# Per-head decay exponents: three row-group matmuls on replicated operand tiles, with the causal mask moved from PSUM accumulation into a clamp on the scalar engine

A Trainium2 kernel in raw Bass, reviewed for correctness before it was run.

## The reference

~~~python
import numpy as np
import jax
import jax.numpy as jnp
def _softmax(x, axis=-1):
    return jax.nn.softmax(x, axis=axis)
def _gelu(x):
    return jax.nn.gelu(x, approximate=True)
def _silu(x):
    return jax.nn.silu(x)
def _sigmoid(x):
    return jax.nn.sigmoid(x)
def _layernorm(x, axis=-1, eps=1e-05):
    m = jnp.mean(x, axis=axis, keepdims=True)
    v = jnp.var(x, axis=axis, keepdims=True)
    return (x - m) / jnp.sqrt(v + eps)
def _scatter_add(tgt, idx, src, axis=0):
    return tgt.at[idx].add(src)
def _segment_sum(src, seg, n):
    return jax.ops.segment_sum(src, seg, n)
kernel_name = 'mk_recurrent_d1_jaxref_r8_e1f749'
def setup_inputs(seed: int=0):
    np.random.seed(seed)
    _w = jnp.asarray
    def _L0_attn_setup():
        import jax, jax.numpy as jnp
        import numpy as np
        H_SIZE = 512
        NH = 128
        HD = 64
        SS = 128
        K = 4
        NG = 8
        CHUNK = 128
        INTER = NH * HD
        CONV_DIM = INTER + 2 * NG * SS
        PROJ = INTER + CONV_DIM + NH
        DT_MIN, DT_MAX = (0.001, 100.0)
        EPS = 1e-05
        GROUP = INTER // NG
        def _ssd(x, Bm, Cm, D, dt, dt_bias):
            Bsz, S, H, P = x.shape
            N = Bm.shape[-1]
            A = -jnp.arange(1, H + 1, dtype=jnp.float32)
            dt = jnp.clip(jax.nn.softplus(dt + dt_bias), DT_MIN, DT_MAX)
            rep = H // Bm.shape[2]
            Bh = jnp.repeat(Bm, rep, axis=2)
            Ch = jnp.repeat(Cm, rep, axis=2)
            nc, L = (S // CHUNK, CHUNK)
            xc = x.reshape(Bsz, nc, L, H, P)
            dtc = dt.reshape(Bsz, nc, L, H)
            Bc = Bh.reshape(Bsz, nc, L, H, N)
            Cc = Ch.reshape(Bsz, nc, L, H, N)
            dA = jnp.swapaxes(dtc, 2, 3) * A[None, None, :, None]
            cs = jnp.cumsum(dA, axis=-1)
            seg = cs[..., :, None] - cs[..., None, :]
            tri = jnp.tril(jnp.ones((L, L), dtype=bool))
            Lmat = jnp.where(tri, jnp.exp(seg), 0.0)
            xdt = xc * dtc[..., None]
            scores = jnp.einsum('bclhn,bcshn->bchls', Cc, Bc) * Lmat
            Ydiag = jnp.einsum('bchls,bcshp->bclhp', scores, xdt)
            decay_states = jnp.exp(cs[..., -1:] - cs)
            states = jnp.einsum('bclhn,bchl,bclhp->bchpn', Bc, decay_states, xdt)
            chunk_decay = jnp.exp(cs[..., -1])
            def step(carry, inp):
                st, cd = inp
                new = carry * cd[:, :, None, None] + st
                return (new, carry)
            st_seq = jnp.moveaxis(states, 1, 0)
            cd_seq = jnp.moveaxis(chunk_decay, 1, 0)
            init = jnp.zeros_like(st_seq[0])
            _, prev = jax.lax.scan(step, init, (st_seq, cd_seq))
            prev = jnp.moveaxis(prev, 0, 1)
            Yoff = jnp.einsum('bclhn,bchpn,bchl->bclhp', Cc, prev, jnp.exp(cs))
            Y = (Ydiag + Yoff).reshape(Bsz, S, H, P) + x * D[None, None, :, None]
            return Y
        key = jax.random.key(seed)
        ks = jax.random.split(key, 5)
        s = 0.02
        return {'hidden_states': jax.random.normal(ks[0], (1, 256, H_SIZE), jnp.float32), 'in_proj_w': jax.random.normal(ks[1], (PROJ, H_SIZE), jnp.float32) * s, 'conv_w': jax.random.normal(ks[2], (CONV_DIM, 1, K), jnp.float32) * 0.1, 'conv_b': jnp.zeros((CONV_DIM,), jnp.float32), 'dt_bias': jnp.ones((NH,), jnp.float32), 'D': jnp.ones((NH,), jnp.float32), 'norm_w': jnp.ones((INTER,), jnp.float32), 'out_proj_w': jax.random.normal(ks[3], (H_SIZE, INTER), jnp.float32) * s}
    _L0_attn_in = _L0_attn_setup()
    def _L0_ffn_setup():
        import jax, jax.numpy as jnp
        import numpy as np
        NUM_EXPERTS = 16
        TOP_K = 2
        INTER = 56
        key = jax.random.key(seed)
        k1, k2, k3, k4, k5 = jax.random.split(key, 5)
        B, S, H = (4, 256, 512)
        scale = 0.02
        return {'hid': jax.random.normal(k1, (B, S, H), dtype=jnp.float32), 'gate_w': jax.random.normal(k2, (NUM_EXPERTS, H), dtype=jnp.float32) * scale, 'u': jax.random.normal(k3, (NUM_EXPERTS * INTER, H), dtype=jnp.float32) * scale, 'g': jax.random.normal(k4, (NUM_EXPERTS * INTER, H), dtype=jnp.float32) * scale, 'd': jax.random.normal(k5, (H, NUM_EXPERTS * INTER), dtype=jnp.float32) * scale}
    _L0_ffn_in = _L0_ffn_setup()
    _d = {'L0_attn_hidden_states': _L0_attn_in['hidden_states'], 'L0_attn_in_proj_w': _L0_attn_in['in_proj_w'], 'L0_attn_conv_w': _L0_attn_in['conv_w'], 'L0_attn_conv_b': _L0_attn_in['conv_b'], 'L0_attn_dt_bias': _L0_attn_in['dt_bias'], 'L0_attn_D': _L0_attn_in['D'], 'L0_attn_norm_w': _L0_attn_in['norm_w'], 'L0_attn_out_proj_w': _L0_attn_in['out_proj_w'], 'L0_ffn_gate_w': _L0_ffn_in['gate_w'], 'L0_ffn_u': _L0_ffn_in['u'], 'L0_ffn_g': _L0_ffn_in['g'], 'L0_ffn_d': _L0_ffn_in['d']}
    _x0 = _d['L0_attn_hidden_states']
    _d['L0_attn_hidden_states'] = jax.random.normal(jax.random.fold_in(jax.random.key(seed), 1), (4, 256, 512), dtype=_x0.dtype)
    del _x0
    return _d
def reference(L0_attn_hidden_states, L0_attn_in_proj_w, L0_attn_conv_w, L0_attn_conv_b, L0_attn_dt_bias, L0_attn_D, L0_attn_norm_w, L0_attn_out_proj_w, L0_ffn_gate_w, L0_ffn_u, L0_ffn_g, L0_ffn_d):
    def _L0_attn_ref(hidden_states, in_proj_w, conv_w, conv_b, dt_bias, D, norm_w, out_proj_w):
        import jax, jax.numpy as jnp
        import numpy as np
        H_SIZE = 512
        NH = 128
        HD = 64
        SS = 128
        K = 4
        NG = 8
        CHUNK = 128
        INTER = NH * HD
        CONV_DIM = INTER + 2 * NG * SS
        PROJ = INTER + CONV_DIM + NH
        DT_MIN, DT_MAX = (0.001, 100.0)
        EPS = 1e-05
        GROUP = INTER // NG
        def _ssd(x, Bm, Cm, D, dt, dt_bias):
            Bsz, S, H, P = x.shape
            N = Bm.shape[-1]
            A = -jnp.arange(1, H + 1, dtype=jnp.float32)
            dt = jnp.clip(jax.nn.softplus(dt + dt_bias), DT_MIN, DT_MAX)
            rep = H // Bm.shape[2]
            Bh = jnp.repeat(Bm, rep, axis=2)
            Ch = jnp.repeat(Cm, rep, axis=2)
            nc, L = (S // CHUNK, CHUNK)
            xc = x.reshape(Bsz, nc, L, H, P)
            dtc = dt.reshape(Bsz, nc, L, H)
            Bc = Bh.reshape(Bsz, nc, L, H, N)
            Cc = Ch.reshape(Bsz, nc, L, H, N)
            dA = jnp.swapaxes(dtc, 2, 3) * A[None, None, :, None]
            cs = jnp.cumsum(dA, axis=-1)
            seg = cs[..., :, None] - cs[..., None, :]
            tri = jnp.tril(jnp.ones((L, L), dtype=bool))
            Lmat = jnp.where(tri, jnp.exp(seg), 0.0)
            xdt = xc * dtc[..., None]
            scores = jnp.einsum('bclhn,bcshn->bchls', Cc, Bc) * Lmat
            Ydiag = jnp.einsum('bchls,bcshp->bclhp', scores, xdt)
            decay_states = jnp.exp(cs[..., -1:] - cs)
            states = jnp.einsum('bclhn,bchl,bclhp->bchpn', Bc, decay_states, xdt)
            chunk_decay = jnp.exp(cs[..., -1])
            def step(carry, inp):
                st, cd = inp
                new = carry * cd[:, :, None, None] + st
                return (new, carry)
            st_seq = jnp.moveaxis(states, 1, 0)
            cd_seq = jnp.moveaxis(chunk_decay, 1, 0)
            init = jnp.zeros_like(st_seq[0])
            _, prev = jax.lax.scan(step, init, (st_seq, cd_seq))
            prev = jnp.moveaxis(prev, 0, 1)
            Yoff = jnp.einsum('bclhn,bchpn,bchl->bclhp', Cc, prev, jnp.exp(cs))
            Y = (Ydiag + Yoff).reshape(Bsz, S, H, P) + x * D[None, None, :, None]
            return Y
        Bsz, S, _ = hidden_states.shape
        proj = hidden_states @ in_proj_w.T
        gate, xBC, dt = jnp.split(proj, [INTER, INTER + CONV_DIM], axis=-1)
        xBC_t = jnp.swapaxes(xBC, 1, 2)
        conv = jax.lax.conv_general_dilated(xBC_t, conv_w, window_strides=(1,), padding=[(K - 1, 0)], feature_group_count=CONV_DIM)
        conv = conv + conv_b[None, :, None]
        xBC = jax.nn.silu(jnp.swapaxes(conv, 1, 2))
        x, Bm, Cm = jnp.split(xBC, [INTER, INTER + NG * SS], axis=-1)
        y = _ssd(x.reshape(Bsz, S, NH, HD), Bm.reshape(Bsz, S, NG, SS), Cm.reshape(Bsz, S, NG, SS), D, dt, dt_bias)
        y = y.reshape(Bsz, S, INTER)
        yg = y * jax.nn.silu(gate)
        yg_g = yg.reshape(Bsz, S, NG, GROUP)
        rstd = jax.lax.rsqrt(jnp.mean(jnp.square(yg_g), axis=-1, keepdims=True) + EPS)
        out = (yg_g * rstd).reshape(Bsz, S, INTER) * norm_w
        return out @ out_proj_w.T
    def _L0_ffn_ref(hid, gate_w, u, g, d):
        import jax, jax.numpy as jnp
        import numpy as np
        NUM_EXPERTS = 16
        TOP_K = 2
        INTER = 56
        B, S, H = hid.shape
        x = hid.reshape(-1, H)
        bs = x.shape[0]
        logits = x @ gate_w.T
        probs = jax.nn.softmax(logits.astype(jnp.float32), axis=-1)
        vals, idx = jax.lax.top_k(probs, TOP_K)
        vals = vals / jnp.sum(vals, axis=-1, keepdims=True)
        rows = jnp.arange(bs)[:, None]
        w = jnp.zeros((bs, NUM_EXPERTS), dtype=jnp.float32).at[rows, idx].set(vals)
        w = w.astype(x.dtype)
        gate_out = (x @ g.T).reshape(bs, NUM_EXPERTS, INTER)
        up_out = (x @ u.T).reshape(bs, NUM_EXPERTS, INTER)
        h = jax.nn.silu(gate_out) * up_out
        d_r = d.reshape(H, NUM_EXPERTS, INTER)
        out = jnp.einsum('bei,hei,be->bh', h, d_r, w)
        return out.reshape(B, S, H)
    x = L0_attn_hidden_states
    xn = _layernorm(x, axis=-1)
    s = _L0_attn_ref(xn, L0_attn_in_proj_w, L0_attn_conv_w, L0_attn_conv_b, L0_attn_dt_bias, L0_attn_D, L0_attn_norm_w, L0_attn_out_proj_w)
    g = _silu(_L0_ffn_ref(xn, L0_ffn_gate_w, L0_ffn_u, L0_ffn_g, L0_ffn_d))
    x = x + s * g
    return x
_drawn_inputs = setup_inputs
def setup_inputs(seed=0):
    import zlib
    import numpy as np
    out = dict(_drawn_inputs(seed))
    spreads = {'L0_attn_conv_b': (0.0, 0.8),
     'L0_attn_dt_bias': (1.0, 0.6),
     'L0_attn_D': (1.0, 0.6),
     'L0_attn_norm_w': (1.0, 0.6)}
    factors = {'L0_attn_in_proj_w': 5.207,
     'L0_attn_conv_w': 7.682,
     'L0_attn_out_proj_w': 5.16,
     'L0_ffn_gate_w': 5.572,
     'L0_ffn_u': 5.185,
     'L0_ffn_g': 5.27,
     'L0_ffn_d': 5.155}
    for name, (base, spread) in spreads.items():
        noise = np.random.default_rng([zlib.crc32(name.encode()), seed]).standard_normal(out[name].shape)
        drawn = base * np.exp(spread * noise) if base else spread * noise
        out[name] = jnp.asarray(drawn.astype(out[name].dtype))
    for name, factor in factors.items():
        out[name] = (out[name] * factor).astype(out[name].dtype)
    return out
~~~

## The kernel before

This version passed the check below.

Parts that the change does not touch are left out, as marked.

~~~python
from contextlib import ExitStack
import numpy as np
import concourse.bass as bass
from concourse import mybir
ALU = mybir.AluOpType
ACT = mybir.ActivationFunctionType
F32 = mybir.dt.float32
F32R = mybir.dt.float32r
U32 = mybir.dt.uint32
P = 128
T = 1024
H = 512
KT = H // P
NH, HD = 128, 64
G = 8
GH = NH // G
NTT = T // P
NX = 10
NGP = 8
NOP = 8
GROUP_PIECES = NX + NGP + NOP
NE, FI = 16, 56
NF = NE * FI // P
NCP = NX * 5
EPS = 1e-5
STG = 4
WXS = 3
PHASE1 = [[("x", 0, m) for m in range(3, NX)], [("x", 1, m) for m in range(3, NX)]]
GATE_PIECES = [("g", 0, i) for i in range(NGP)]
OUT_PIECES = [("o", 0, i) for i in range(NOP)]
SEQ = []
for _i, _x in enumerate(PHASE1[0]):
    SEQ += [_x, GATE_PIECES[_i]]
SEQ += [GATE_PIECES[7]]
SEQ += OUT_PIECES + [("x", 1, m) for m in range(3)]
SEQ += PHASE1[1]
SEQ += [("x", 2, m) for m in range(3)]
POS = {p: i for i, p in enumerate(SEQ)}
NPIECE = len(SEQ)
assert NPIECE % STG == 0
DTV = 4 + 2 * G
INIT = 12
AHEAD = 3
C_ID, C_TRI, C_NGT, C_A, C_IOTA, C_RC, CW = 0, 128, 512, 640, 768, 784, 784 + 1024
def constants():
    c = np.zeros((P, CW), np.float32)
    i = np.arange(P)
    le = (i[:, None] <= i[None, :]).astype(np.float32)
    c[:, C_ID:C_ID + P] = np.eye(P)
    c[:, C_TRI:C_TRI + 3 * P] = np.concatenate([le, np.ones((P, P)), le], 1)
    c[:, C_NGT:C_NGT + P] = -(i[:, None] > i[None, :]).astype(np.float32)
    c[:, C_A:C_A + NH] = -(np.arange(NH) + 1)
    c[:, C_IOTA:C_IOTA + NE] = np.arange(NE)
    rc = np.zeros((P, 2, 4, P), np.float32)
# ... lines 55 to 58 left out
    return c
def selector():
    return (np.arange(NE)[:, None] == np.arange(NE * FI)[None, :] // FI).astype(np.float32)
def build(nc, hid, wstream, wdt, cparams, nweight, dtb, dvec, rw, consts, sel, out):
    with ExitStack() as ctx:
        def sb(name, shape, dt=F32):
            return ctx.enter_context(nc.sbuf_tensor(name, shape, dt))
        def psum(name, shape):
            return ctx.enter_context(nc.psum_tensor(name, shape, F32))
        def sem(name):
            return ctx.enter_context(nc.semaphore(name))
        cs_rows = nc.dram_tensor("cs_rows", [2, NTT, NH, P], F32).ap()
        cs_cols = nc.dram_tensor("cs_cols", [4, 2, NH, 3, P], F32).ap()
        dt_scr = nc.dram_tensor("dt_scr", [P, G, 2, P], F32).ap()
        xT_hi = sb("xT_hi", [P, KT, T], F32R)
        xT_lo = sb("xT_lo", [P, KT, T], F32R)
        stg = sb("stg", [P, STG, H])
        wx_hi = sb("wx_hi", [P, WXS, KT, P], F32R)
        wx_lo = sb("wx_lo", [P, WXS, KT, P], F32R)
        wg_hi = sb("wg_hi", [P, 2, KT, H], F32R)
        wg_lo = sb("wg_lo", [P, 2, KT, H], F32R)
        wo_hi = sb("wo_hi", [P, NOP, H], F32R)
        wo_lo = sb("wo_lo", [P, NOP, H], F32R)
        acc = sb("acc", [P, NTT, H])
        xdt = sb("xdt", [P, 4, GH * HD])
        bc = sb("bc", [P, 2, H])
        gm = sb("gm", [P, 2, 3, P])
        decay = sb("decay", [P, 2, 3, 4, P])
        rowt = [sb(f"rowt{i}", [NE, 2, 4, P], F32R) for i in range(2)]
        colt = [sb(f"colt{i}", [10, 3, P], F32R) for i in range(2)]
        conv = sb("conv", [P, 3, H])
        th = sb("th", [P, 2, H])
        xc = sb("xc", [P, 2, H])
        yg = sb("yg", [P, 2, 2, GH * HD])
        yT_hi = sb("yT_hi", [P, NOP, P], F32R)
        yT_lo = sb("yT_lo", [P, NOP, P], F32R)
        cst = sb("cst", [P, C_A])
        dtg = sb("dtg", [P, 2, NTT, GH])
        cpar = sb("cpar", [P, NCP])
        cps = sb("cps", [P, NX, 5])
        nwt = sb("nwt", [P, NOP])
        junk = sb("junk", [P, H], mybir.dt.bfloat16)
        ssq = sb("ssq", [P, 2, 2, 2])
        msq = sb("msq", [P, 2, 2])
        rstd = sb("rstd", [P, 2, 2])
        mhalf = sb("mhalf", [P, NTT])
        st6 = sb("st6", [P, NTT, 6])
        mv2 = sb("mv2", [P, NTT, 2])
        ident_b = sb("ident_b", [P, P], mybir.dt.bfloat16)
        mask_b = sb("mask_b", [P, P], mybir.dt.bfloat16)
        ident = cst[:, C_ID:C_ID + P]
        tri3 = cst[:, C_TRI:C_TRI + 3 * P]
        ngt = cst[:, C_NGT:C_NGT + P]
        pj = [psum(f"pj{i}", [P, H]) for i in range(2)]
        seg = psum("seg", [P, 3, H])
        xbank = [pj[0][:, :], pj[1][:, :], seg[:, 2, :]]
        gbank = [pj[1][:, :], pj[0][:, :]]
        yb = psum("yb", [P, H])
        tb = psum("tb", [P, H])
        ob = psum("ob", [P, H])
        fbank = [[pj[0][:, :], pj[1][:, :]], [seg[:, 0, :], seg[:, 1, :]]]
        tbank = [tb[:, :], yb[:, :], ob[:, :]]
        names = """consts tail pw xn_st xn_v xn_p xn xn_T xT_hi xT_lo wdt_hi wdt_lo pdt dt_raw dt_T z sp_a sp_e sp_l dtv dt_scr cs_p
            cs_hi cs_lo scr init hi lo cpar cps nw dtload pj tap conv tanh silu xt xdt bc_prod gm
            segs exp w y xD u sg yg sq ms rstd yT yhi ylo o acc frl rt_q rt_c rt_p rt_e rt_d rt_x rt_s rt_T
            rt_hi rt_lo selr fp fth fa fhi flo fo fot fr outs xre""".split()
        S = {n: sem("s_" + n) for n in names}
        s_load = [sem(f"s_load{i}") for i in range(STG)]
        s_hid = [sem(f"s_hid{i}") for i in range(NTT)]
        s_rc = [sem(f"s_rc{i}") for i in range(2)]
        def grown(g, half, per, k):
            return g * (2 * per) + (half * per + k)
        def at(g, half, per, k):
            return grown(g, half, per, k) + 1
        def pieces_until(g, p):
            if p[0] == "x" and p[1] == 0 and p[2] < AHEAD:
                return g * NPIECE + (p[2] + 1)
# ... lines 136 to 150 left out
        FSEQ = [("x", 0, i) for i in range(2 * NF)] + [("o", 0, i) for i in range(NF)] \
            + [("x", 1, i) for i in range(2 * NF)]
        FPOS = {p: i for i, p in enumerate(FSEQ)}
        def f32(ap):
            return ap.bitcast(F32)
        block = ctx.enter_context(nc.Block())
        dA = decay[:, 0].rearrange("p b h l -> p (b h l)")[:, 0:NTT * NH].rearrange("p (t h) -> p t h", t=NTT)
        dtall = xdt[:, 0]
        tmp1 = xdt[:, 1]
        tmp2 = xdt[:, 2]
        ygf = yg[:, :, :, :].rearrange("p a b c -> p (a b c)")
        drg = ygf[:, 0:2 * G * P].rearrange("p (g a x) -> p g a x", g=G, a=2)
        wdt_raw = ygf[:, 2048:2048 + H]
        dtb_t = ygf[:, 2560:2560 + NH]
        d_t = gm[:, 0, 0, :]
        extra = ygf[:, 2816:2816 + (C_RC - C_A)]
        rcr = conv[0:10, 0:2].rearrange("p a b -> p (a b)")
        cs_hi_t = wg_hi[:, 0].rearrange("p k c -> p (k c)")[:, 0:12 * P].rearrange("p (t l) -> p t l", t=12)
        cs_lo_t = wg_lo[:, 0].rearrange("p k c -> p (k c)")[:, 0:12 * P].rearrange("p (t l) -> p t l", t=12)
        hT_hi = wg_hi[:, :, :, :].rearrange("p a k c -> p (a k) c")
        hT_lo = wg_lo[:, :, :, :].rearrange("p a k c -> p (a k) c")
        wT_hi = yT_hi[0:NE].rearrange("p a b -> p (a b)")
        wT_lo = yT_lo[0:NE].rearrange("p a b -> p (a b)")
        selraw = decay[0:NE, 0].rearrange("p b h l -> p (b h l)")[:, 0:NE * FI]
        rw_raw = bc[:, 0, 0:KT * NE]
        rt = gm[:, :, :, :].rearrange("p a b c -> p (a b c)")
        le = rt[:, 0:128].rearrange("p (t e) -> p t e", t=NTT)
        mx8 = rt[:, 128:192].rearrange("p (t e) -> p t e", t=NTT)
        ix8 = rt[:, 192:256].rearrange("p (t e) -> p t e", t=NTT)
        ixf = rt[:, 256:320].rearrange("p (t e) -> p t e", t=NTT)
        den = rt[:, 320:328]
        rden = rt[:, 328:336]
        w2 = rt[:, 336:352].rearrange("p (t e) -> p t e", t=NTT)
        wr = rt[:, 352:480].rearrange("p (t e) -> p t e", t=NTT)
        iota = rt[:, 496:512]
        rwh = wg_hi[:, 1, 3, 0:KT * NE].rearrange("p (k e) -> p k e", k=KT)
        rwl = wg_lo[:, 1, 3, 0:KT * NE].rearrange("p (k e) -> p k e", k=KT)
        wr1 = rt[:, 512:640].rearrange("p (t e) -> p t e", t=NTT)
        sel_all = rowt[0][:, :, :, :].rearrange("k c h l -> k (c h l)")
        @block.sync
        def _(sp):
            for i in range(NTT):
                nc.sync.dma_start(acc[:, i, :], hid[i * P:(i + 1) * P, :]).then_inc(s_hid[i], 16)
                if i == 0:
                    nc.sync.dma_start(cst[:, :], consts[:, 0:C_A]).then_inc(S["consts"], 16)
                    nc.sync.dma_start(wdt_raw, wdt).then_inc(S["pw"], 16)
            nc.sync.dma_start(dtb_t, dtb).then_inc(S["tail"], 16)
            nc.sync.dma_start(d_t, dvec).then_inc(S["tail"], 16)
            nc.sync.dma_start(extra, consts[:, C_A:C_RC]).then_inc(S["tail"], 16)
            nc.sync.dma_start(rcr, consts[0:10, C_RC:CW]).then_inc(S["tail"], 16)
            nc.sync.dma_start(cpar[:, :], cparams[0]).then_inc(S["cpar"], 16)
            for k in range(AHEAD):
                nc.sync.dma_start(stg[:, k % STG, :], wstream[k]).then_inc(s_load[k % STG], 16)
            sp.wait_ge(S["cs_hi"], 3)
            sp.wait_ge(S["cs_lo"], 3)
            for part, src in enumerate((cs_hi_t, cs_lo_t)):
                nc.sync.dma_start(cs_rows[part].rearrange("t h l -> h t l"), f32(src[:, 0:8, :])).then_inc(S["scr"], 16)
                for blk, first, step in ((0, 0, 2), (1, 8, 1), (2, 1, 2)):
                    nc.sync.dma_start(cs_cols[:, part, :, blk, :].rearrange("b h s -> h b s"),
                                      f32(src[:, first:first + 3 * step + 1:step, :])).then_inc(S["scr"], 16)
            sp.wait_ge(S["scr"], 8 * 16)
            sp.wait_ge(S["init"], INIT)
            def load_piece(g, p):
                k = AHEAD + POS[p]
                sp.wait_ge(S["lo"], g * NPIECE + max(k - STG + 1, 1))
                nc.sync.dma_start(stg[:, k % STG, :],
                                  wstream[bass.ds(piece_source(g, p), 1)].rearrange("o p c -> (o p) c")
                                  ).then_inc(s_load[k % STG], 16)
            def load_exponents(g, half, n):
                b, q = n // 4, n % 4
                bb = 2 * half + b
                sp.wait_ge(S["segs"], at(g, half, 8, max(n - 1, 0)))
                h0 = g * GH + 4 * q
                nc.sync.dma_start(f32(rowt[n % 2][0:2]), cs_rows[:, 2 * bb:2 * bb + 2, bass.ds(h0, 4), :]
                                  ).then_inc(s_rc[n % 2], 16)
                for part in range(2):
                    nc.sync.dma_start(f32(colt[n % 2][2 + 4 * part:6 + 4 * part]),
                                      cs_cols[bb, part, bass.ds(h0, 4), :, :]).then_inc(s_rc[n % 2], 16)
            with nc.sync.Fori(0, G) as g:
                for half in range(2):
                    load_exponents(g, half, 0)
                    load_exponents(g, half, 1)
                    lo, hi = ((0, 15), (26, 33))[half]
                    for p in SEQ[lo:hi]:
                        load_piece(g, p)
                        if half == 0 and p == SEQ[3]:
                            sp.wait_ge(S["dt_scr"], 16)
                            sp.wait_ge(S["xD"], at(g, 0, 8, 0))
                            nc.sync.dma_start(dtg[:, :, :, :].rearrange("p a t h -> p (a t h)"),
                                              dt_scr[:, bass.ds(g, 1)].rearrange("p o a x -> p (o a x)")
                                              ).then_inc(S["dtload"], 16)
                    if half == 0:
                        sp.wait_ge(S["ylo"], at(g, 0, 8, 4))
                        nc.sync.dma_start(nwt[:, :], nweight[bass.ds(g, 1)].rearrange("o p c -> (o p) c")
                                          ).then_inc(S["nw"], 16)
# ... lines 246 to 257 left out
            sp.wait_ge(S["y"], at(G, 0, 8, 0))
            nc.sync.dma_start(rw_raw, rw).then_inc(S["frl"], 16)
            nc.sync.dma_start(selraw, sel).then_inc(S["frl"], 16)
            nc.sync.dma_start(iota, consts[:, C_IOTA:C_IOTA + NE]).then_inc(S["frl"], 16)
            sp.wait_ge(S["xD"], at(G, 0, 8, 0))
            for i in range(NTT):
                nc.sync.dma_start(xdt[:, i // 2, (i % 2) * H:(i % 2 + 1) * H], hid[i * P:(i + 1) * P, :]
                                  ).then_inc(S["xre"], 16)
            for i, (kind, half, j) in list(enumerate(FSEQ))[AHEAD:]:
                k = K0 + i
                sp.wait_ge(S["lo"], k - STG + 1)
                src = FFN0 + (j if kind == "x" else 2 * NF + j)
                nc.sync.dma_start(stg[:, k % STG, :], wstream[src]).then_inc(s_load[k % STG], 16)
            for i in range(NTT):
                sp.wait_ge(S["fr"], 3 * (i + 1))
                nc.sync.dma_start(out[i * P:(i + 1) * P, :], acc[:, i, :]).then_inc(S["outs"], 16)
            sp.wait_ge(S["outs"], 16 * NTT)
        @block.tensor
        def _(pe):
            for name in "pj xt bc_prod segs y yT o".split():
                nc.tensor.sem_inc(S[name], 1)
            def product(dst, hi_w, lo_w, hi_x, lo_x, first, last):
                nc.tensor.matmul(dst, hi_w, hi_x, start=first, stop=False)
                nc.tensor.matmul(dst, hi_w, lo_x, start=False, stop=False)
                return nc.tensor.matmul(dst, lo_w, hi_x, start=False, stop=last)
            pe.wait_ge(S["consts"], 16)
            for i in range(NTT):
                pe.wait_ge(S["xn"], i + 1)
# ... lines 286 to 313 left out
            pe.wait_ge(S["cs_lo"], 3)
            pe.wait_ge(S["init"], INIT)
            def x_chunk(g, half, m):
                pe.wait_ge(S["lo"], pieces_until(g, ("x", half, m)))
                if m < 2:
                    pe.wait_ge(S["sg"], at(g, half, 8, 0))
                elif m == 2:
                    pe.wait_ge(S["exp"], at(g, half, 8, 0))
                else:
                    pe.wait_ge(S["conv"], at(g, half, 3 * NX, 3 * (m - 2)))
                tok = slice(half * H, (half + 1) * H)
                for k in range(KT):
# ... lines 326 to 337 left out
            def bc_products(g, half):
                pe.wait_ge(S["silu"], at(g, half, NX, 2))
                pe.wait_ge(S["exp"], at(g, half, 8, 0))
                for b in range(2):
                    t0 = 2 * b * P
                    nc.tensor.matmul(seg[:, b, 0:2 * P], bc[:, 0, t0:t0 + P], bc[:, 1, t0:t0 + 2 * P],
                                     start=True, stop=True)
                    mm = nc.tensor.matmul(seg[:, b, 2 * P:3 * P], bc[:, 0, t0 + P:t0 + 2 * P],
                                          bc[:, 1, t0 + P:t0 + 2 * P], start=True, stop=True)
                mm.then_inc(S["bc_prod"], 1)
            def exponents(g, half, n):
                if n == 0:
                    pe.wait_ge(S["gm"], at(g, half, 2, 2))
                    pe.wait_ge(S["conv"], at(g, half, 3 * NX, 27))
                pe.wait_ge(S["exp"], at(g, half, 8, n))
                pe.wait_ge(s_rc[n % 2], grown(g, half, 4 * 48, 48 * (n // 2 + 1)))
                for blk in range(3):
                    masked = blk != 1
                    mm = nc.tensor.matmul(seg[:, blk, :], colt[n % 2][:, blk, :],
                                          rowt[n % 2][0:10, min(blk, 1)].rearrange("k h l -> k (h l)"),
                                          start=True, stop=not masked)
                    if masked:
                        mm = nc.tensor.matmul(seg[:, blk, :].rearrange("p (h l) -> p h l", h=4), ident_b[:, :],
                                              mask_b[:, :].unsqueeze(1).to_broadcast([P, 4, P]),
                                              start=False, stop=True)
                mm.then_inc(S["segs"], 1)
            def gate_chunk(g, half, n):
                o, t = (n // 2) % 2, 4 * half + 2 * (n // 4) + n % 2
                if half == 0 and n in (0, 2):
                    pe.wait_ge(S["lo"], pieces_until(g, ("g", 0, 4 * o + 3)))
                if n < 2:
                    pe.wait_ge(S["conv"], at(g, half, 3 * NX, 3 * (8, 10)[n]))
                else:
                    pe.wait_ge(S["sg"], at(g, half, 8, n - 1))
                for k in range(KT):
                    mm = product(gbank[n % 2], xT_hi[:, k, t * P:(t + 1) * P], xT_lo[:, k, t * P:(t + 1) * P],
                                 wg_hi[:, o, k, :], wg_lo[:, o, k, :], k == 0, k == KT - 1)
# ... lines 375 to 390 left out
            def y_turn(g, half, b, done, c, r):
                if r == 0 and c == 0:
                    pe.wait_ge(S["yg"], at(g, half, 8, 4 if done else 0))
                pe.wait_ge(S["ylo"], at(g, half, 8, done + 2 * c + r))
                for i in range(4):
                    col = (4 * r + i) * P
                    mm = nc.tensor.transpose(tb[:, i * P:(i + 1) * P], yg[:, b, c, col:col + P], ident)
                mm.then_inc(S["yT"], 1)
            def out_proj(g, half, done, c, ks=range(NOP)):
                if ks[0] == 0:
                    pe.wait_ge(S["ylo"], at(g, half, 8, done + 2 * c + 2))
                    pe.wait_ge(S["acc"], at(g, half, 4, done // 2 + c))
                    if half == 0 and done:
                        pe.wait_ge(S["lo"], pieces_until(g, ("o", 0, 7)))
# ... lines 405 to 443 left out
            pe.wait_ge(S["rt_lo"], 1)
            pe.wait_ge(S["exp"], at(G, 0, 8, 0))
            for i in range(2):
                tok = slice(i * H, (i + 1) * H)
                for k in range(KT):
                    mm = product(seg[0:NE, i, :], rwh[:, k, :], rwl[:, k, :], xT_hi[:, k, tok], xT_lo[:, k, tok],
                                 k == 0, k == KT - 1)
                mm.then_inc(S["rt_q"], 1)
            def experts_in(half, f, part):
                i = 2 * f + part
                tok = slice(half * H, (half + 1) * H)
# ... lines 455 to 478 left out
            def expert_weights():
                pe.wait_ge(S["rt_s"], 1)
                pe.wait_ge(S["exp"], at(G, 0, 8, 0))
                for i in range(NTT):
                    mm = nc.tensor.transpose(seg[0:NE, i // 4, (i % 4) * P:(i % 4 + 1) * P], wr[:, i, :], ident)
                mm.then_inc(S["rt_T"], 1)
                pe.wait_ge(S["rt_hi"], 2)
                pe.wait_ge(S["rt_lo"], 2)
                pe.wait_ge(S["selr"], 1)
            for half in range(2):
# ... lines 489 to 500 left out
                pe.wait_ge(S["flo"], NF * (half + 1))
                pe.wait_ge(S["acc"], at(G, 0, 4, 2))
                if half == 0:
                    pe.wait_ge(S["lo"], K0 + FPOS[("o", 0, NF - 1)] + 1)
# ... lines 505 to 513 left out
        def _(act):
# ... lines 515 to 531 left out
            act.wait_ge(S["sp_a"], 1)
            nc.scalar.activation(tmp2, tmp1, ACT.Exp, scale=-1.0).then_inc(S["sp_e"], 1)
            act.wait_ge(S["sp_e"], 1)
            nc.scalar.activation(tmp1, tmp2, ACT.Ln, bias=1.0).then_inc(S["sp_l"], 1)
# ... lines 536 to 549 left out
            nc.scalar.dma_start(dt_scr, drg).then_inc(S["dt_scr"], 16)
            act.wait_ge(S["init"], INIT)
            act.wait_ge(S["cs_hi"], 3)
            act.wait_ge(S["scr"], 8 * 16)
            def tap(g, half, m):
# ... lines 555 to 558 left out
                nc.scalar.activation(conv[:, m % 3, :], xbank[m % 3], ACT.Identity,
                                     bias=cps[:, m, 4:5], scale=cps[:, m, 3:4]).then_inc(S["tap"], 1)
            def x_tanh(g, half, m):
                act.wait_ge(S["conv"], at(g, half, 3 * NX, 3 * (m + 1)))
                if m < 2:
                    act.wait_ge(S["yg"], at(g, half, 8, 0))
                else:
                    act.wait_ge(S["silu"], at(g, half, NX, m - 1))
                nc.scalar.activation(th[:, m % 2, :], conv[:, m % 3, :], ACT.Tanh).then_inc(S["tanh"], 1)
            def gate_tanh(g, half, n):
                act.wait_ge(S["pj"], at(g, half, 18, NX + n + 1))
                if n < 2:
                    act.wait_ge(S["silu"], at(g, half, NX, 9 + n))
                else:
                    act.wait_ge(S["yg"], at(g, half, 8, n - 1))
                nc.scalar.activation(th[:, n % 2, :], gbank[n % 2], ACT.Tanh, scale=0.5).then_inc(S["tanh"], 1)
            def decays(g, half, n):
                act.wait_ge(S["segs"], at(g, half, 8, n + 1))
                act.wait_ge(S["y"], at(g, half, 8, max(n - 1, 0)))
                nc.scalar.activation(decay[:, n % 2].rearrange("p b h l -> p (b h l)"),
                                     seg[:, :, :].rearrange("p b c -> p (b c)"), ACT.Exp).then_inc(S["exp"], 1)
            def square(g, half, n):
                b, o, c = n // 4, (n // 2) % 2, n % 2
                act.wait_ge(S["yg"], at(g, half, 8, n + 1))
                act.wait_ge(S["ms"], at(g, half, 4, 2 if b else 0))
                act.wait_ge(S["sq"], at(g, half, 8, n))
                nc.scalar.activation(junk[:, :], yg[:, b, c, o * H:(o + 1) * H], ACT.Square,
                                     accum_out=ssq[:, b, c, o:o + 1]).then_inc(S["sq"], 1)
            def y_hi(g, half, done, c, r):
                act.wait_ge(S["yT"], at(g, half, 8, done + 2 * c + r + 1))
                act.wait_ge(S["o"], at(g, half, 4, done // 2 + c))
                if half == 0 and done == 4:
                    act.wait_ge(S["nw"], 16 * g + 16)
                for i in range(4):
                    k = 4 * r + i
                    ins = nc.scalar.activation(yT_hi[:, k, :], tb[:, i * P:(i + 1) * P], ACT.Copy,
                                               scale=nwt[:, k:k + 1])
                ins.then_inc(S["yhi"], 1)
            with nc.scalar.Fori(0, G) as g:
                for half in range(2):
# ... lines 599 to 634 left out
                    square(g, half, 7)
            act.wait_ge(S["frl"], 48)
            act.wait_ge(S["sg"], at(G, 0, 8, 0))
            nc.scalar.activation(rwh.rearrange("p k e -> p (k e)"), rw_raw, ACT.Copy).then_inc(S["rt_hi"], 1)
            act.wait_ge(S["xt"], at(G, 0, 8, 0))
            for i in range(2):
                act.wait_ge(S["rt_q"], i + 1)
                nc.scalar.activation(xc[0:NE, i, :], seg[0:NE, i, :], ACT.Copy).then_inc(S["rt_c"], 1)
            y_hi(G, 0, 0, 0, 0)
            y_hi(G, 0, 0, 0, 1)
            act.wait_ge(S["rt_d"], 1)
            nc.scalar.activation(le, le, ACT.Exp).then_inc(S["rt_e"], 1)
            y_hi(G, 0, 0, 1, 0)
            y_hi(G, 0, 0, 1, 1)
            def ffn_split(kind, half, j):
# ... lines 650 to 654 left out
                nc.scalar.activation(piece_dest((kind, 0, j), 0), stg[:, k % STG, :], ACT.Copy).then_inc(S["hi"], 1)
            act.wait_ge(S["yg"], at(G, 0, 8, 0))
            for half in range(2):
                for f in range(NF):
                    e = half * NF + f
                    act.wait_ge(S["fp"], 3 * e + 1)
                    if e >= 1:
                        act.wait_ge(S["fa"], 3 * e)
                    nc.scalar.activation(th[:, 0, :], fbank[e % 2][0], ACT.Tanh, scale=0.5).then_inc(S["fth"], 1)
                    if e == 0:
                        act.wait_ge(S["rt_T"], 1)
                        act.wait_ge(S["o"], at(G, 0, 4, 2))
                        nc.scalar.activation(wT_hi[:, :], seg[0:NE, 0:2, :].rearrange("p b c -> p (b c)"), ACT.Copy
# ... lines 668 to 689 left out
        def _(pool):
# ... lines 691 to 698 left out
            def split_lo(k_value, p, k):
                pool.wait_ge(S["hi"], k_value)
                nc.gpsimd.tensor_tensor(piece_dest(p, 1), stg[:, k % STG, :], f32(piece_dest(p, 0)),
                                        ALU.subtract).then_inc(S["lo"], 1)
            nc.gpsimd.memset(f32(wo_hi[:, 1:, :]), 0.0).then_inc(S["init"], 1)
            nc.gpsimd.memset(f32(wo_lo[:, 1:, :]), 0.0).then_inc(S["init"], 1)
            pool.wait_ge(S["xn_T"], NTT)
            nc.gpsimd.memset(acc[:, :, :], 0.0).then_inc(S["init"], 1)
            for k in range(AHEAD):
                split_lo(k + 1, ("x", 0, k), k)
            pool.wait_ge(S["dtv"], 3)
            pool.wait_ge(S["wdt_lo"], 1)
            nc.gpsimd.memset(yg[:, 1, :, :], 0.0).then_inc(S["init"], 1)
            pool.wait_ge(S["init"], INIT)
            def d_term(g, half, b, o):
                pool.wait_ge(S["xdt"], at(g, half, 8, 8))
                pool.wait_ge(S["yT"], at(g, half, 8, 4 if b else 0))
                pool.wait_ge(S["sq"], at(g, half, 8, 0))
                for c in range(2):
                    src = xdt[:, 2 * b + c, o * H:(o + 1) * H].rearrange("p (h d) -> p h d", d=HD)
                    r = dtg[:, 1, 4 * half + 2 * b + c, 8 * o:8 * o + 8].unsqueeze(2).to_broadcast([P, 8, HD])
                    nc.gpsimd.tensor_tensor(yg[:, b, c, o * H:(o + 1) * H].rearrange("p (h d) -> p h d", d=HD),
                                            src, r, ALU.mult).then_inc(S["xD"], 1)
            def inverse_rms(g, half, b):
                first = b == 1
                pool.wait_ge(S["ms"], at(g, half, 4, 2 if first else 4))
                pool.wait_ge(S["acc"], at(g, half, 4, 0))
                nc.gpsimd.tensor_tensor(rstd[:, b, :], msq[:, b, :], mhalf[:, 0:2], ALU.pow
                                        ).then_inc(S["rstd"], 1)
            with nc.gpsimd.Fori(0, G) as g:
                for half in range(2):
# ... lines 730 to 756 left out
        def _(dve):
            for name in "conv silu xdt gm w u sg yg ms ylo acc".split():
                nc.vector.sem_inc(S[name], 1)
            nc.vector.memset(ssq[:, :, :, :], 0.0).then_inc(S["init"], 1)
            nc.vector.memset(nwt[:, :], 1.0).then_inc(S["init"], 1)
            def tile_stats(i):
                dve.wait_ge(s_hid[i], 16)
                nc.vector.bn_stats(st6[:, i, :], acc[:, i, :]).then_inc(S["xn_st"], 1)
                dve.wait_ge(S["xn_st"], 2 * i + 1)
                nc.vector.bn_aggr(mv2[:, i, :], st6[:, i, :]).then_inc(S["xn_st"], 1)
                dve.wait_ge(S["xn_st"], 2 * i + 2)
                nc.vector.tensor_scalar(mv2[:, i, 1:2], mv2[:, i, 1:2], EPS, None, ALU.add).then_inc(S["xn_v"], 1)
            def tile_normalize(i):
                dve.wait_ge(S["xn_p"], i + 2)
                nc.vector.tensor_scalar(acc[:, i, :], acc[:, i, :], mv2[:, i, 0:1], mv2[:, i, 1:2],
                                        ALU.subtract, ALU.mult).then_inc(S["xn"], 1)
            def tile_lo(i):
                dve.wait_ge(S["xT_hi"], i + 1)
                sl = slice(i * P, (i + 1) * P)
                nc.vector.tensor_tensor(xT_lo[:, :, sl], tbank[i % 3].rearrange("p (k t) -> p k t", k=KT),
                                        f32(xT_hi[:, :, sl]), ALU.subtract).then_inc(S["xT_lo"], 1)
            for i in range(NTT + 3):
                if i < NTT:
                    tile_stats(i)
                if 1 <= i <= NTT:
                    tile_normalize(i - 1)
                if i >= 3:
                    tile_lo(i - 3)
            dve.wait_ge(S["wdt_hi"], 1)
            nc.vector.tensor_tensor(wo_lo[:, 0, :], wdt_raw, f32(wo_hi[:, 0, :]), ALU.subtract
                                    ).then_inc(S["wdt_lo"], 1)
            dve.wait_ge(S["consts"], 16)
            nc.vector.tensor_copy(ident_b[:, :], ident).then_inc(S["init"], 1)
            nc.vector.tensor_scalar(mask_b[:, :], tri3[:, 0:P], 1e9, -1e9, ALU.mult, ALU.add).then_inc(S["init"], 1)
            dve.wait_ge(S["tail"], 64)
            for i in range(2):
                nc.vector.tensor_copy(rowt[i][0:10].rearrange("k c h l -> k (c h l)"), rcr).then_inc(S["init"], 1)
                nc.vector.tensor_scalar(colt[i][:, :, :].rearrange("k c l -> k (c l)"), rcr[:, 0:3 * P], 0.0, 1.0,
                                        ALU.mult, ALU.add).then_inc(S["init"], 1)
            for i in range(2):
                dve.wait_ge(S["dt_T"], i + 1)
                nc.vector.tensor_tensor(dtall[:, 512 * i:512 * i + 512].rearrange("p (t h) -> p t h", t=4),
                                        seg[:, i, :].rearrange("p (t h) -> p t h", t=4),
                                        dtb_t.unsqueeze(1).to_broadcast([P, 4, NH]), ALU.add).then_inc(S["z"], 1)
            dve.wait_ge(S["sp_l"], 1)
            dve.wait_ge(S["z"], 2)
            nc.vector.scalar_tensor_tensor(out=tmp2, in0=dtall, scalar=0.0, in1=tmp1, op0=ALU.max, op1=ALU.add
                                           ).then_inc(S["dtv"], 1)
            dve.wait_ge(S["dtv"], 1)
            nc.vector.tensor_scalar(tmp1, tmp2, 0.001, 100.0, ALU.max, ALU.min).then_inc(S["dtv"], 1)
            dve.wait_ge(S["dtv"], 2)
            nc.vector.tensor_tensor(dA, tmp1.rearrange("p (t h) -> p t h", t=NTT),
# ... lines 809 to 816 left out
            for gi in range(G):
# ... lines 818 to 820 left out
                nc.vector.tensor_tensor(drg[:, gi, 1, :].rearrange("p (t h) -> p t h", t=NTT),
                                        tmp2.rearrange("p (t h) -> p t h", t=NTT)[:, :, hs],
                                        d_t[:, hs].unsqueeze(1).to_broadcast([P, NTT, GH]),
                                        ALU.mult).then_inc(S["dtv"], 1)
            def conv_taps(g, half, m):
                x = xbank[m % 3].rearrange("p (b t) -> p b t", b=2)
                y = conv[:, m % 3, :].rearrange("p (b t) -> p b t", b=2)
                dve.wait_ge(S["tap"], at(g, half, NX, m + 1))
                for s in (1, 2, 3):
                    if s > 1:
                        dve.wait_ge(S["conv"], at(g, half, 3 * NX, 3 * m + s - 1))
                    nc.vector.scalar_tensor_tensor(out=y[:, :, s:], in0=x[:, :, 0:256 - s],
                                                   scalar=cps[:, m, 3 - s:4 - s], in1=y[:, :, s:],
                                                   op0=ALU.mult, op1=ALU.add).then_inc(S["conv"], 1)
            def x_silu(g, half, m):
                dve.wait_ge(S["tanh"], at(g, half, 18, m + 1))
                dve.wait_ge(S["conv"], at(g, half, 3 * NX, 3 * m + 3))
                if m < 2:
                    dst = bc[:, m, :]
# ... lines 840 to 843 left out
                nc.vector.scalar_tensor_tensor(out=dst, in0=th[:, m % 2, :], scalar=1.0, in1=conv[:, m % 3, :],
                                               op0=ALU.add, op1=ALU.mult).then_inc(S["silu"], 1)
            def x_times_dt(g, half, j):
                dve.wait_ge(S["xt"], at(g, half, 8, j + 1))
                if j == 0:
                    if half == 0:
                        dve.wait_ge(S["dtload"], 16 * g + 16)
                    dve.wait_ge(S["y"], at(g, half, 8, 0))
                    dve.wait_ge(S["xD"], at(g, half, 8, 0))
                dt = dtg[:, 0, 4 * half:4 * half + 4, 2 * j:2 * j + 2].unsqueeze(3).to_broadcast([P, 4, 2, HD])
                nc.vector.tensor_tensor(xdt[:, :, j * P:(j + 1) * P].rearrange("p t (h d) -> p t h d", h=2),
# ... lines 855 to 861 left out
            def block_weights(g, half, n):
                dve.wait_ge(S["exp"], at(g, half, 8, n + 1))
                if n == 0:
                    dve.wait_ge(S["gm"], at(g, half, 2, 2))
# ... lines 866 to 868 left out
            def gate_silu(g, half, n):
                dve.wait_ge(S["tanh"], at(g, half, 18, NX + n + 1))
                nc.vector.scalar_tensor_tensor(out=th[:, n % 2, :], in0=th[:, n % 2, :], scalar=1.0,
                                               in1=gbank[n % 2], op0=ALU.add, op1=ALU.mult
                                               ).then_inc(S["sg"], 1)
            def add_scan(g, half, n):
                b, q = n // 4, n % 4
                dve.wait_ge(S["y"], at(g, half, 8, n + 1))
                dve.wait_ge(S["xD"], at(g, half, 8, 4 * b + 2 * (q // 2) + 2))
                dst = yg[:, b, :, q * 256:(q + 1) * 256]
                nc.vector.tensor_tensor(dst, yb[:, :].rearrange("p (c x) -> p c x", c=2), dst, ALU.add
                                        ).then_inc(S["u"], 1)
            def apply_gate(g, half, n):
                b, o, c = n // 4, (n // 2) % 2, n % 2
                dve.wait_ge(S["u"], at(g, half, 8, (n // 2) * 2 + 2))
                dve.wait_ge(S["sg"], at(g, half, 8, n + 1))
                dst = yg[:, b, c, o * H:(o + 1) * H]
                nc.vector.tensor_tensor(dst, dst, th[:, n % 2, :], ALU.mult).then_inc(S["yg"], 1)
            def mean_square(g, half, b):
                k = 0 if b == 1 else 2
# ... lines 889 to 1027 left out
def kernel(**inputs):
# ... lines 1029 to 1069 left out
    args = [nc.dram_tensor(k, v.shape, mybir.dt.from_np(v.dtype), kind="ExternalInput").ap()
            for k, v in arrays.items()]
    out = nc.dram_tensor("out", (T, H), F32, kind="ExternalOutput").ap()
# ... lines 1073 to 1076 left out
~~~

## The change

The change makes the segment-sum exponents cheaper on the tensor engine. The operands of the three blocks now sit at partitions 0, 32 and 64, so the three K=10 matmuls fall in different row groups and write three PSUM banks, and the two bf16 mask matmuls disappear. The scalar engine computes `exp(-relu(-seg))` on the two diagonal blocks, so entries above the diagonal stay at most 1, and the triangular factor already in `gm` zeroes them. The DRAM scratch for the column sums is re-laid so that one DMA per block fills its eight column rows, and the expert selector gets its own tile.

~~~diff
--- before.py
+++ after.py
@@ -38,9 +38,9 @@
 POS = {p: i for i, p in enumerate(SEQ)}
 NPIECE = len(SEQ)
 assert NPIECE % STG == 0
 DTV = 4 + 2 * G
-INIT = 12
+INIT = 18
 AHEAD = 3
 C_ID, C_TRI, C_NGT, C_A, C_IOTA, C_RC, CW = 0, 128, 512, 640, 768, 784, 784 + 1024
 def constants():
     c = np.zeros((P, CW), np.float32)
@@ -67,9 +67,9 @@
             return ctx.enter_context(nc.psum_tensor(name, shape, F32))
         def sem(name):
             return ctx.enter_context(nc.semaphore(name))
         cs_rows = nc.dram_tensor("cs_rows", [2, NTT, NH, P], F32).ap()
-        cs_cols = nc.dram_tensor("cs_cols", [4, 2, NH, 3, P], F32).ap()
+        cs_cols = nc.dram_tensor("cs_cols", [4, 3, 2, NH, P], F32).ap()
         dt_scr = nc.dram_tensor("dt_scr", [P, G, 2, P], F32).ap()
         xT_hi = sb("xT_hi", [P, KT, T], F32R)
         xT_lo = sb("xT_lo", [P, KT, T], F32R)
         stg = sb("stg", [P, STG, H])
@@ -83,10 +83,11 @@
         xdt = sb("xdt", [P, 4, GH * HD])
         bc = sb("bc", [P, 2, H])
         gm = sb("gm", [P, 2, 3, P])
         decay = sb("decay", [P, 2, 3, 4, P])
-        rowt = [sb(f"rowt{i}", [NE, 2, 4, P], F32R) for i in range(2)]
-        colt = [sb(f"colt{i}", [10, 3, P], F32R) for i in range(2)]
+        rowt = [sb(f"rowt{i}", [74, 4, P], F32R) for i in range(2)]
+        colt = [sb(f"colt{i}", [74, P], F32R) for i in range(2)]
+        selt = sb("selt", [NE, 2, 4, P], F32R)
         conv = sb("conv", [P, 3, H])
         th = sb("th", [P, 2, H])
         xc = sb("xc", [P, 2, H])
         yg = sb("yg", [P, 2, 2, GH * HD])
@@ -103,10 +104,8 @@
         rstd = sb("rstd", [P, 2, 2])
         mhalf = sb("mhalf", [P, NTT])
         st6 = sb("st6", [P, NTT, 6])
         mv2 = sb("mv2", [P, NTT, 2])
-        ident_b = sb("ident_b", [P, P], mybir.dt.bfloat16)
-        mask_b = sb("mask_b", [P, P], mybir.dt.bfloat16)
         ident = cst[:, C_ID:C_ID + P]
         tri3 = cst[:, C_TRI:C_TRI + 3 * P]
         ngt = cst[:, C_NGT:C_NGT + P]
         pj = [psum(f"pj{i}", [P, H]) for i in range(2)]
@@ -119,9 +118,9 @@
         fbank = [[pj[0][:, :], pj[1][:, :]], [seg[:, 0, :], seg[:, 1, :]]]
         tbank = [tb[:, :], yb[:, :], ob[:, :]]
         names = """consts tail pw xn_st xn_v xn_p xn xn_T xT_hi xT_lo wdt_hi wdt_lo pdt dt_raw dt_T z sp_a sp_e sp_l dtv dt_scr cs_p
             cs_hi cs_lo scr init hi lo cpar cps nw dtload pj tap conv tanh silu xt xdt bc_prod gm
-            segs exp w y xD u sg yg sq ms rstd yT yhi ylo o acc frl rt_q rt_c rt_p rt_e rt_d rt_x rt_s rt_T
+            segs exp drop w y xD u sg yg sq ms rstd yT yhi ylo o acc frl rt_q rt_c rt_p rt_e rt_d rt_x rt_s rt_T
             rt_hi rt_lo selr fp fth fa fhi flo fo fot fr outs xre""".split()
         S = {n: sem("s_" + n) for n in names}
         s_load = [sem(f"s_load{i}") for i in range(STG)]
         s_hid = [sem(f"s_hid{i}") for i in range(NTT)]
@@ -163,9 +162,9 @@
         wdt_raw = ygf[:, 2048:2048 + H]
         dtb_t = ygf[:, 2560:2560 + NH]
         d_t = gm[:, 0, 0, :]
         extra = ygf[:, 2816:2816 + (C_RC - C_A)]
-        rcr = conv[0:10, 0:2].rearrange("p a b -> p (a b)")
+        rcr = conv[0:74, 0, :]
         cs_hi_t = wg_hi[:, 0].rearrange("p k c -> p (k c)")[:, 0:12 * P].rearrange("p (t l) -> p t l", t=12)
         cs_lo_t = wg_lo[:, 0].rearrange("p k c -> p (k c)")[:, 0:12 * P].rearrange("p (t l) -> p t l", t=12)
         hT_hi = wg_hi[:, :, :, :].rearrange("p a k c -> p (a k) c")
         hT_lo = wg_lo[:, :, :, :].rearrange("p a k c -> p (a k) c")
@@ -185,9 +184,9 @@
         iota = rt[:, 496:512]
         rwh = wg_hi[:, 1, 3, 0:KT * NE].rearrange("p (k e) -> p k e", k=KT)
         rwl = wg_lo[:, 1, 3, 0:KT * NE].rearrange("p (k e) -> p k e", k=KT)
         wr1 = rt[:, 512:640].rearrange("p (t e) -> p t e", t=NTT)
-        sel_all = rowt[0][:, :, :, :].rearrange("k c h l -> k (c h l)")
+        sel_all = selt[:, :, :, :].rearrange("k c h l -> k (c h l)")
         @block.sync
         def _(sp):
             for i in range(NTT):
                 nc.sync.dma_start(acc[:, i, :], hid[i * P:(i + 1) * P, :]).then_inc(s_hid[i], 16)
@@ -196,18 +195,19 @@
                     nc.sync.dma_start(wdt_raw, wdt).then_inc(S["pw"], 16)
             nc.sync.dma_start(dtb_t, dtb).then_inc(S["tail"], 16)
             nc.sync.dma_start(d_t, dvec).then_inc(S["tail"], 16)
             nc.sync.dma_start(extra, consts[:, C_A:C_RC]).then_inc(S["tail"], 16)
-            nc.sync.dma_start(rcr, consts[0:10, C_RC:CW]).then_inc(S["tail"], 16)
+            for blk in range(3):
+                nc.sync.dma_start(rcr[32 * blk:32 * blk + 10, :], consts[0:10, C_RC:C_RC + H]).then_inc(S["tail"], 16)
             nc.sync.dma_start(cpar[:, :], cparams[0]).then_inc(S["cpar"], 16)
             for k in range(AHEAD):
                 nc.sync.dma_start(stg[:, k % STG, :], wstream[k]).then_inc(s_load[k % STG], 16)
             sp.wait_ge(S["cs_hi"], 3)
             sp.wait_ge(S["cs_lo"], 3)
             for part, src in enumerate((cs_hi_t, cs_lo_t)):
                 nc.sync.dma_start(cs_rows[part].rearrange("t h l -> h t l"), f32(src[:, 0:8, :])).then_inc(S["scr"], 16)
                 for blk, first, step in ((0, 0, 2), (1, 8, 1), (2, 1, 2)):
-                    nc.sync.dma_start(cs_cols[:, part, :, blk, :].rearrange("b h s -> h b s"),
+                    nc.sync.dma_start(cs_cols[:, blk, part, :, :].rearrange("b h s -> h b s"),
                                       f32(src[:, first:first + 3 * step + 1:step, :])).then_inc(S["scr"], 16)
             sp.wait_ge(S["scr"], 8 * 16)
             sp.wait_ge(S["init"], INIT)
             def load_piece(g, p):
@@ -220,13 +220,14 @@
                 b, q = n // 4, n % 4
                 bb = 2 * half + b
                 sp.wait_ge(S["segs"], at(g, half, 8, max(n - 1, 0)))
                 h0 = g * GH + 4 * q
-                nc.sync.dma_start(f32(rowt[n % 2][0:2]), cs_rows[:, 2 * bb:2 * bb + 2, bass.ds(h0, 4), :]
-                                  ).then_inc(s_rc[n % 2], 16)
-                for part in range(2):
-                    nc.sync.dma_start(f32(colt[n % 2][2 + 4 * part:6 + 4 * part]),
-                                      cs_cols[bb, part, bass.ds(h0, 4), :, :]).then_inc(s_rc[n % 2], 16)
+                for blk in range(3):
+                    p0 = 32 * blk
+                    nc.sync.dma_start(f32(rowt[n % 2][p0:p0 + 2]), cs_rows[:, 2 * bb + min(blk, 1), bass.ds(h0, 4), :]
+                                      ).then_inc(s_rc[n % 2], 16)
+                    nc.sync.dma_start(f32(colt[n % 2][p0 + 2:p0 + 10]), cs_cols[bb, blk, :, bass.ds(h0, 4), :]
+                                      ).then_inc(s_rc[n % 2], 16)
             with nc.sync.Fori(0, G) as g:
                 for half in range(2):
                     load_exponents(g, half, 0)
                     load_exponents(g, half, 1)
@@ -349,18 +350,13 @@
                 if n == 0:
                     pe.wait_ge(S["gm"], at(g, half, 2, 2))
                     pe.wait_ge(S["conv"], at(g, half, 3 * NX, 27))
                 pe.wait_ge(S["exp"], at(g, half, 8, n))
-                pe.wait_ge(s_rc[n % 2], grown(g, half, 4 * 48, 48 * (n // 2 + 1)))
+                pe.wait_ge(s_rc[n % 2], grown(g, half, 4 * 96, 96 * (n // 2 + 1)))
                 for blk in range(3):
-                    masked = blk != 1
-                    mm = nc.tensor.matmul(seg[:, blk, :], colt[n % 2][:, blk, :],
-                                          rowt[n % 2][0:10, min(blk, 1)].rearrange("k h l -> k (h l)"),
-                                          start=True, stop=not masked)
-                    if masked:
-                        mm = nc.tensor.matmul(seg[:, blk, :].rearrange("p (h l) -> p h l", h=4), ident_b[:, :],
-                                              mask_b[:, :].unsqueeze(1).to_broadcast([P, 4, P]),
-                                              start=False, stop=True)
+                    rows = slice(32 * blk, 32 * blk + 10)
+                    mm = nc.tensor.matmul(seg[:, blk, :], colt[n % 2][rows, :],
+                                          rowt[n % 2][rows].rearrange("k h l -> k (h l)"), start=True, stop=True)
                 mm.then_inc(S["segs"], 1)
             def gate_chunk(g, half, n):
                 o, t = (n // 2) % 2, 4 * half + 2 * (n // 4) + n % 2
                 if half == 0 and n in (0, 2):
@@ -574,10 +570,13 @@
                 nc.scalar.activation(th[:, n % 2, :], gbank[n % 2], ACT.Tanh, scale=0.5).then_inc(S["tanh"], 1)
             def decays(g, half, n):
                 act.wait_ge(S["segs"], at(g, half, 8, n + 1))
                 act.wait_ge(S["y"], at(g, half, 8, max(n - 1, 0)))
-                nc.scalar.activation(decay[:, n % 2].rearrange("p b h l -> p (b h l)"),
-                                     seg[:, :, :].rearrange("p b c -> p (b c)"), ACT.Exp).then_inc(S["exp"], 1)
+                d = decay[:, n % 2].rearrange("p b h l -> p b (h l)")
+                nc.scalar.activation(d[:, 0:3:2, :], seg[:, 0:3:2, :], ACT.Relu, scale=-1.0).then_inc(S["drop"], 1)
+                nc.scalar.activation(d[:, 1, :], seg[:, 1, :], ACT.Exp).then_inc(S["drop"], 1)
+                act.wait_ge(S["drop"], grown(g, half, 16, 2 * n + 2))
+                nc.scalar.activation(d[:, 0:3:2, :], d[:, 0:3:2, :], ACT.Exp, scale=-1.0).then_inc(S["exp"], 1)
             def square(g, half, n):
                 b, o, c = n // 4, (n // 2) % 2, n % 2
                 act.wait_ge(S["yg"], at(g, half, 8, n + 1))
                 act.wait_ge(S["ms"], at(g, half, 4, 2 if b else 0))
@@ -785,15 +784,16 @@
             dve.wait_ge(S["wdt_hi"], 1)
             nc.vector.tensor_tensor(wo_lo[:, 0, :], wdt_raw, f32(wo_hi[:, 0, :]), ALU.subtract
                                     ).then_inc(S["wdt_lo"], 1)
             dve.wait_ge(S["consts"], 16)
-            nc.vector.tensor_copy(ident_b[:, :], ident).then_inc(S["init"], 1)
-            nc.vector.tensor_scalar(mask_b[:, :], tri3[:, 0:P], 1e9, -1e9, ALU.mult, ALU.add).then_inc(S["init"], 1)
-            dve.wait_ge(S["tail"], 64)
+            dve.wait_ge(S["tail"], 96)
             for i in range(2):
-                nc.vector.tensor_copy(rowt[i][0:10].rearrange("k c h l -> k (c h l)"), rcr).then_inc(S["init"], 1)
-                nc.vector.tensor_scalar(colt[i][:, :, :].rearrange("k c l -> k (c l)"), rcr[:, 0:3 * P], 0.0, 1.0,
-                                        ALU.mult, ALU.add).then_inc(S["init"], 1)
+                for blk in range(3):
+                    rows = slice(32 * blk, 32 * blk + 10)
+                    nc.vector.tensor_copy(rowt[i][rows].rearrange("k h l -> k (h l)"), rcr[rows, :]
+                                          ).then_inc(S["init"], 1)
+                    nc.vector.tensor_scalar(colt[i][rows, :], rcr[rows, 0:P], 0.0, 1.0,
+                                            ALU.mult, ALU.add).then_inc(S["init"], 1)
             for i in range(2):
                 dve.wait_ge(S["dt_T"], i + 1)
                 nc.vector.tensor_tensor(dtall[:, 512 * i:512 * i + 512].rearrange("p (t h) -> p t h", t=4),
                                         seg[:, i, :].rearrange("p (t h) -> p t h", t=4),
~~~

## The check

The check is the build for the chip, then a run in the instruction-level simulator with its race detector on. The run must end, and the outputs must be finite and agree with the reference within bounds. The ways it can end:

A. it passes
B. a data race: two accesses to the same memory (SBUF, PSUM or DRAM) that nothing orders, a PSUM bank conflict among them
C. a semaphore race: a wait that different increments can meet, or an increment or clear that is not ordered with a wait and can change what the wait sees
D. deadlock or hang: instructions wait on each other for ever, whether the build finds the cycle, the simulator stops, or the run times out
E. NaN or inf turns up in an output or on the way
F. wrong values: finite, but they differ from the reference by more than the check allows
G. a read of memory that was never written or still holds another tile's data, or an access out of bounds
H. the build refuses the kernel: no space, an operand or instruction that the hardware rules do not allow, or a check of the builder such as low-precision accumulation
I. the chip stops the program with an error

## The review, before the run

**Column load (least trust).** The destination `colt[n % 2][p0 + 2:p0 + 10]` is [8, 128]. The source `cs_cols[bb, blk, :, bass.ds(h0, 4), :]` is [2, 4, 128], with strides NH·P, P and 1. The first two source dims cannot merge, because NH·P is not 4·P. Every other DMA shown has equal shapes on both sides, often through an explicit rearrange. A builder that demands equal shapes would refuse this one. If only the element count and order matter, part·4 + h lands on row 2 + 4·part + h, which is the old order. The SBUF side is a plain 8-partition pattern.

**Row load.** `cs_rows[:, 2 * bb + min(blk, 1), ...]` is [2, 4, 128] into [2, 4, 128]. Block 0 takes the first tile and blocks 1 and 2 the second, as before.

**Semaphore counts.**
- `init`: Pool gives 4 (`wo_hi`, `wo_lo`, `acc`, `yg`), `ssq` and `nwt` give 2, and the new loops give 2·3·2 = 12. The total is 18 = `INIT`.
- `tail`: six DMAs give 96, which matches `dve.wait_ge(S["tail"], 96)`.
- `s_rc`: six DMAs of 16 give 96 per n. Each slot is used four times per half, so `grown(g, half, 4 * 96, 96 * (n // 2 + 1))` is right.
- `drop`: two per n and 16 per half, with no seed increment. `grown(g, half, 16, 2 * n + 2)` can be met only when both producers are done.
- `scr`: still eight DMAs.

**Reuse of `rowt` and `colt`.** A load for n waits for `segs` at n−1, so the matmuls of n−2 on the same slot have finished. Those matmuls had waited for their own loads, so two generations of one slot never overlap on `s_rc`. The initial fills precede the loads through the `init` wait on SP.

**`seg` banks.** Relu reads banks 0 and 2, and the first Exp reads bank 1. Both complete before the `drop` wait passes. Only then does the last Exp issue and raise `exp`, which PE awaits before it rewrites `seg`. The three matmuls use different banks, so their row groups do not collide in PSUM. The PSUM page of the Trainium skill forbids different row tiles in one bank at once.

**`decay`.** The read-after-write on ACT is guarded by `drop`. Reuse of the slot still waits for `y` at n−1. DVE sees `exp` only after all three blocks are final. In-place Exp with identical patterns is safe.

**Matmul operands.** `colt[rows, :]` and `rowt[rows]` start together at 0, 32 or 64, which are legal row positions. K is 10, M is 128, N is 512, and each is a single start/stop group. Whether float32r at a row offset meets a builder rule is a smaller doubt.

**Uninitialised bytes.** Rows 10–31 and 42–63 are never written, but every DVE read and every matmul uses only `32 * blk` to `32 * blk + 10`. `rcr` is filled on exactly those rows. The first 512 constant columns are the c=0 plane; the old code used both planes with the same column operand, so their signs should agree.

**Numerics.** On and below the diagonal seg ≤ 0 up to rounding, so the clamp changes nothing that matters. Above it the result is 1, not 0, so the product must be masked in `gm`. That line is not shown, but `tri3` is [le, ones, le], the layout of the three `bc_products` blocks, and its last two planes have no other visible purpose. Nothing can overflow: Relu gives 0 for positive seg. Block 1 is a sum of non-positive terms and needs no clamp.

**Slices.** `0:3:2` yields two blocks on both operands, [P, 2, 512].

**Space and aliasing.** `rowt`, `colt`, `selt` take 9 KiB per partition. The old `rowt`, `colt` and bf16 mask tiles took 11.5 KiB. `selt` has no other user. `rcr` sits in `conv`, which ACT first overwrites after its `init` wait.

The remaining risk is the builder's view of the [8, 128] against [2, 4, 128] copy. The copy looks deliberate, since the scratch was re-laid for it, and the hardware takes a separate pattern per side.

A 0.67, B 0.03, C 0.02, D 0.02, E 0.01, F 0.05, G 0.03, H 0.16, I 0.01

Forecast: A.

## The result

The version passed the check. It also gave the right result on a Trainium2 chip.

## Which parts matter

Each of these was run through the same check:

- the change without its part at lines 189 to 200 (from `sel_all = rowt[0][:, :, :, :].rearrange("k c h l -> k (c h l)")`) of the kernel before: was refused by the build ("IndexError: too many indices for AP: access pattern is 3-dimensional, but 4 were indexed /   line 1072, in kernel: build(nc, *args, out) /   line 188, in build: sel_all = rowt[0][:, :, :, :].rearrange("k c h l -> k (c h l)")")
- the change without its part at lines 209 to 228 (from `nc.sync.dma_start(cs_cols[:, part, :, blk, :].rearrange("b h s -> h b `) of the kernel before: was refused by the build ("AssertionError: in_.size() = 65536, out.size() = 1024 in_.shape = (128, 4, 128), out.shape = (2, 4, 128) /   line 1072, in kernel: build(nc, *args, out) /   line 189, in build: @block.sync")

## Why

The version passed the check and was right on a chip. Most of the reasoning below is read from the code. The two runs with a part left out settle only two build-time dependencies.

**Scratch layout.** `cs_cols` became `[4, 3, 2, NH, P]`, so the store had to become `cs_cols[:, blk, part, :, :]`. Without lines 209 to 228, the old index `cs_cols[:, part, :, blk, :]` fixes the size-3 and `NH` dims. That leaves (4, 2, 128), rearranged to (2, 4, 128). The build stopped with `in_.size() = 65536, out.size() = 1024`: 128·4·128 against 2·4·128.

The column load copies [2, 4, 128] into [8, 128], 1024 elements on each side. The full version built with it and gave right values, so this copy is accepted and lands on row 2 + 4·part + h. The build stopped before reaching the old load, so that run says nothing about the load.

**Selector.** `rowt` lost a dimension, and `sel_all` used to view it with four indices. Without lines 189 to 200 the build gave the `IndexError` at that line. `selt` keeps the four-dimensional shape. That part also holds the three `rcr` loads, which the build did not reach.

**Load counts.** Six DMAs of 16 give 96 per load, with four loads per slot and half. The wait is `grown(g, half, 4 * 96, 96 * (n // 2 + 1))`, which reaches 384 at n = 6. With the old 48, three of six completions' worth of increments would have let the matmul read rows still in flight (not run). Before load n, SP waits for `segs` at n−1. With its seed, that means the matmuls of n−2 on the same slot are done, so two loads of one slot never share the count.

**Start-up counts.** `INIT` loses the two mask fills and the four old operand fills, then gains 12: 12 − 6 + 12 = 18. `tail` goes from 4·16 to 6·16. A stale 64 would let VectorE read `rcr` before all of it had landed (not run).

**The `drop` wait.** `Relu` and the first `Exp` each add one, and the wait is for 2n+2 within a half. The change adds no seed for `drop`, so `grown` is right. Using `at` would ask for one more than ACT has issued, and ACT would wait for ever on itself (not run). The wait also makes the increment of `exp` come after block 1 is final and after all three banks of `seg` have been read.

**Mask.** Above the diagonal, `Relu` with `scale=-1.0` gives 0 and the last `Exp` gives 1. Something later must zero it. The lines that form `gm` are left out; the right result shows that these entries do not reach the output. A plain `Exp` on the unmasked blocks could overflow, since seg is positive there and grows with the head index (not run).

**Matmuls.** Each block reads rows `32 * blk` to `32 * blk + 10` of both operands and writes its own `seg[:, blk, :]` as one complete group. Rows 10–31 and 42–63 are never written. Every read shown stays off them; a single copy over all 74 rows would have touched them (not run).

The evidence does not show whether the change is faster, or which single wait is indispensable.

## On a chip

The Trainium skill's PSUM page says that matmuls from different row tiles writing one bank and quadrant at once collide on the chip; nothing shown says whether the check's test for PSUM bank conflicts covers two matmuls. By the code each row group here writes its own 512-column slice of `seg`, and the chip run gave the right result. No speed is shown.

## The review in hindsight

The forecast was right. The deciding step was the recount: `init` 18, `tail` 96, `s_rc` 96 per load, `drop` two per n with no seed. With it went the slot argument that the matmuls of n−2 finish before load n.

The review placed least trust in the [8, 128] against [2, 4, 128] copy and left it open: "A builder that demands equal shapes would refuse this one." No line shown decides that. The other branch, "If only the element count and order matter", gave the row order that the passing run bears out. Weighing H at 0.16 for an undecided builder rule was fair.

On the mask, the review inferred from the [le, ones, le] layout of `tri3` that `gm` already zeroes the upper triangle, and said that the line is not shown. The result agrees with that inference. There is no real flaw to name.

## What to carry to other kernels

When a scratch tensor's dimensions are reordered, redo every index into it on both the storing and the loading side; here the old store index was refused for unequal sizes. When a tile loses a dimension, look for other views that borrow it, as `sel_all` did. When one load becomes several DMAs on one semaphore, recount every wait on it: the Trainium skill's DMA page says that only the full count means that all data has landed.
